# A change to a kernel

A Trainium2 kernel in raw Bass. Each change is traced through the code before it is run; then its result is given, and at the end why.

## The inputs

From the reference program:

~~~python
kernel_name = 'mk_xattn_ffn_d2_seqx_r8_d4d31c'
~~~

The reference program's inputs, by name, type and shape:

~~~text
x: float32 [16, 128, 128]
ctx_1024: float32 [16, 128, 128]
L0_xattn_Wq: float32 [128, 8]
L0_xattn_bq: float32 [8]
L0_xattn_Wout: float32 [128, 128]
L0_xattn_bout: float32 [128]
L0_ffn_fc1_A: float32 [32, 128, 64]
L0_ffn_fc1_B: float32 [32, 64, 512]
L0_ffn_fc2_A: float32 [32, 512, 64]
L0_ffn_fc2_B: float32 [32, 64, 128]
L0_ffn_fc1_logits: float32 [32]
L0_ffn_fc2_logits: float32 [32]
L1_xattn_Wq: float32 [128, 128]
L1_xattn_bq: float32 [128]
L1_xattn_Wk: float32 [128, 128]
L1_xattn_bk: float32 [128]
L1_xattn_Wv: float32 [128, 128]
L1_xattn_bv: float32 [128]
L1_xattn_Wo: float32 [128, 128]
L1_xattn_bo: float32 [128]
L1_ffn_w_r1: float32 [128, 32]
L1_ffn_b_r1: float32 [32]
L1_ffn_w_r2: float32 [32, 8]
L1_ffn_b_r2: float32 [8]
L1_ffn_w_h1: float32 [128, 32]
L1_ffn_b_h1: float32 [32]
L1_ffn_w_h2: float32 [32, 1]
L1_ffn_b_h2: float32 [1]
L1_ffn_expert_w1: float32 [8, 256, 64]
L1_ffn_expert_b1: float32 [8, 64]
L1_ffn_expert_w2: float32 [8, 64, 384]
L1_ffn_expert_b2: float32 [8, 384]
L1_ffn_w_s1: float32 [256, 64]
L1_ffn_b_s1: float32 [64]
L1_ffn_w_s2: float32 [64, 384]
L1_ffn_b_s2: float32 [384]
L1_ffn_shared_weight: float32 []
L1_ffn_w_f1: float32 [128, 256]
L1_ffn_b_f1: float32 [256]
L1_ffn_w_f2: float32 [256, 128]
L1_ffn_b_f2: float32 [128]
L1_ffn_integration_weight: float32 [128]
L1_ffn_mu: float32 [128]
~~~

## The kernel

This version passes the check below. Parts that the changes do not touch are left out, as marked.

~~~python
import numpy as np
import concourse.bass as bass
from concourse import mybir
from contextlib import ExitStack
B, S, D = 16, 128, 128
T = B * S
CH = 512
NCH = T // CH
BPC = CH // S
DH, HEADS = 8, 16
NF = S // 2 + 1
TOPK = int(2 * np.log(256))
PRIM, RANK, FF = 32, 64, 512
KC = PRIM * RANK // 128
FT = FF // 128
E, H, HT = 8, 64, 4
ITER = 2
EPS = 1e-5
NEG = -3.0e38
ORDER = (0, 7, 1, 2, 3, 4, 5, 6)
TILES = ((0, None), (1, 0), (1, 1), (2, 0), (2, 1), (3, 0), (3, 1))
NT = len(TILES)
PACK_A = [("wv", 128, D), ("wq8", 128, DH), ("bq8", 128, DH), ("log1", 128, PRIM), ("log2", 128, PRIM),
# ... lines 24 to 26 left out
VK = D + DH
VB = CH // VK
VG = -(-B // VB)
PACK_B = [("ew1", 128, 2 * E * H), ("ws1", 128, 4 * H), ("wq", 128, D), ("bq", 128, 1),
# ... lines 31 to 35 left out
PACK_C = [("ew2", 128, HT * 3 * D), ("ws2", 128, 3 * D), ("eb2", 128, 3 * D), ("bs2", 128, 3 * D)]
def columns(layout):
    at, out = 0, {}
    for name, rows, cols in layout:
        out[name] = (rows, at, cols)
        at += cols
    return out, at
def build(nc, d_xtok, d_xT, d_ctxT, d_packA, d_packB, d_packC, d_a1, d_b1, d_a2, d_b2, d_out):
    F, BF, U32 = mybir.dt.float32, mybir.dt.bfloat16, mybir.dt.uint32
    FR = mybir.dt.float32r
    ALU, ACT, AX = mybir.AluOpType, mybir.ActivationFunctionType, mybir.AxisListType
# ... lines 47 to 49 left out
    SCALE = 1.0 / float(np.sqrt(np.float32(D)))
    ctx = ExitStack()
    with ctx:
        def sb(name, shape, dt=F):
            return ctx.enter_context(nc.sbuf_tensor(name, shape, dt))
        sems = {}
        def sem(name):
            if name not in sems:
                sems[name] = ctx.enter_context(nc.semaphore(name))
            return sems[name]
# ... lines 60 to 73 left out
        PIECE = KC * 128
        ring_at = nc.sbuf_base
        ring = sb("ring", [128, 5 * PIECE])
        def b1_piece(i):
            return ring[:, i * PIECE:(i + 1) * PIECE].rearrange("p (k n) -> p k n", n=FF)
        def a2_piece(f):
            at = (f + 4) % 5
            return ring[:, at * PIECE:(at + 1) * PIECE].rearrange("p (k n) -> p k n", k=KC)
        KP = PIECE // FF
        def A(name, a=0, b=None):
            r, at, n = colA[name]
            return pA[0:r, at + a:at + (n if b is None else b)]
        def W(name, a=0, b=None):
            r, at, n = colB[name]
            return pB[0:r, at + a:at + (n if b is None else b)]
        ps = ctx.enter_context(nc.psum_tensor("ps", [128, 8 * CH], F))
        bank = [ps[:, i * CH:(i + 1) * CH] for i in range(8)]
# ... lines 91 to 140 left out
        xi = sb("xi", [128, T])
# ... lines 142 to 145 left out
        rt = sb("rt", [128, 7, B])
# ... lines 147 to 152 left out
        def C(name):
            r, at, n = colC[name]
            return ring[0:r, PC0 + at:PC0 + at + n]
        idx = ring[:, IDX0:IDX0 + T].bitcast(BF).rearrange("p (c a n) -> p c a n", c=NCH, a=2)
        m72 = xtok_f[:, 0:T // 2].bitcast(BF)
        cb = hB_f[:, :].rearrange("p (c a n) -> p c a n", c=NCH, a=2)
        onesb = sb("onesb", [128, CH], BF)
        bp_e = sb("bp_e", [128, 3 * D], BF)
        bp_s = sb("bp_s", [128, 3 * D], BF)
        piece = xtok_f[:, 0:9 * D].bitcast(BF).rearrange("p (q n) -> p q n", q=3)
        brem = ctxT[:, 2 * CH:2 * CH + 6 * D]
        iwh = sb("iwh", [128, 1])
        bh2h = sb("bh2h", [128, 1])
        half_col = sb("half_col", [128, 1])
        vT = a1_f
        hid_f = sb("hid", [128, HT * CH])
        hid = hid_f[:, :].rearrange("p (f n) -> p f n", f=HT)
        hs = wz[:, 2 * CH:3 * CH]
        hsh = sb("hsh", [128, 2, CH], FR)
        hm = (wz[:, 0:2 * CH].rearrange("p (k n) -> p k n", k=2),
              ring[:, IDX0 + T:IDX0 + T + 2 * CH].rearrange("p (k n) -> p k n", k=2))
        hm_even = sb("hm_even", [128, 2, NT, CH], FR)
# ... lines 175 to 180 left out
        def placed(name, cols, at):
            return nc.alloc_sbuf_tensor_at(name, [128, cols], FR, offset=at)[:, :]
        w1x_hi = placed("w1x_hi", W1C, b2_at)
        w1x_lo = placed("w1x_lo", W1C, pB_at + 4 * colB["ew1"][1])
        x_hi, x_lo = (placed(n, CH, xtok_at + 4 * (2 + i) * CH) for i, n in enumerate(("x_hi", "x_lo")))
        v_hi, v_lo = placed("v_hi", CH, b2_at + 4 * W1C), placed("v_lo", CH, pA_at)
        bg = kv[:, 0:6 * CH].rearrange("p (a k n) -> p a k n", a=2, k=3)
        ne = kv[:, 6 * CH:7 * CH]
        th = kv[:, 7 * CH:8 * CH]
# ... lines 190 to 193 left out
        rr = ctxT[:, 3 * CH:4 * CH]
        res = xT
        def ck(c):
            return slice(c * CH, (c + 1) * CH)
        ident = A("ident")
        block = ctx.enter_context(nc.Block())
        def hid_bank(s, j):
            return bank[(1, 0, 5, 0, 5)[j] if s == 0 else (6, 7)[j % 2]]
        def vk_bank(g):
            return bank[2 + g % 2][:, 0:VB * VK].rearrange("p (b n) -> p b n", b=VB)
        STEPS = ITER * NCH
        ALPHA, BETA, GATE = 0, 1, 2
        def parts(s):
            return (BETA, GATE) if s < NCH else (BETA, ALPHA, GATE)
        def group(s, i):
            return 2 * s + i if s < NCH else 2 * NCH + 3 * (s - NCH) + i
        def group_of(s, part):
            return group(s, parts(s).index(part))
        def owner(n):
            s = next(r for r in range(STEPS) if n < group(r, len(parts(r))))
            return s, parts(s)[n - group(s, 0)]
        LAST = group(STEPS - 1, 2)
        def group_ps(n):
            return ps[:, (n % 2) * 3 * CH:(n % 2 + 1) * 3 * CH].rearrange("p (k n) -> p k n", k=3)
        def masked(s):
            return hm_odd if s % 2 else hm_even
        SLOTS = NCH + 2
        LN = {("ffn", 0): 0, ("ffn", 1): 1}
# ... lines 222 to 226 left out
        def _(sp):
# ... lines 228 to 243 left out
            for c in range(NCH):
                sp.wait_ge(sem("res"), c + 1)
                sp.dma_start(d_out[:, ck(c)], res[:, ck(c)]).then_inc(sem("out"), 16)
            sp.wait_ge(sem("out"), 16 * NCH)
        @block.gpsimd
# ... lines 249 to 268 left out
        def _(act):
# ... lines 270 to 274 left out
            act.activation(cw[:, :, :], bank[1][0:NF, 0:2 * D].rearrange("p (a d) -> p a d", a=2),
                           ACT.Copy).then_inc(sem("cw"), 1)
            act.wait_ge(sem("wvo_ps"), 1)
            act.activation(A("wv"), bank[6][:, 0:D], ACT.Copy).then_inc(sem("wvo"), 1)
            for g in range(VG):
                b0, nb = g * VB, min(VB, B - g * VB)
# ... lines 281 to 288 left out
            act.wait_ge(sem("negmax"), 1)
            act.activation(ecor[:, 0, :], cor[:, 0, :], ACT.Exp, bias=red[:, 6:7]).then_inc(sem("ecor"), 1)
            act.wait_ge(sem("w1_ps"), 1)
            act.activation(w1[:, :], bank[6][:, :], ACT.Copy).then_inc(sem("w1"), 1)
            act.wait_ge(sem("y_ps"), 1)
            act.activation(yb[:, :], bank[4][:, 0:128], ACT.Identity, bias=A("bout")).then_inc(sem("yb"), 1)
            def ln_evac(which, c, dst):
                act.wait_ge(sem("zt_ps"), LN[which, c] + 1)
                act.activation(dst, bank[6][:, :], ACT.Copy).then_inc(sem("z"), 1)
            def z_ffn(c):
                if c >= 2:
                    act.wait_ge(sem("fh_ps"), FT * (c - 1))
                ln_evac("ffn", c, zT[:, c % 2, :])
            def z_att(c):
                if c >= 1:
                    act.wait_ge(sem("q_ps"), c)
                ln_evac("att", c, z3[:, :])
            def gelus(c, tiles):
                for f in tiles:
                    act.wait_ge(sem("fh_ps"), FT * c + f + 1)
                    if c >= 2:
                        act.wait_ge(sem("fo_ps"), c - 1)
                    act.activation(hB[:, c % 2, f, :], bank[2 + f % 2][:, :], ACT.Gelu_apprx_tanh)\
                        .then_inc(sem("fh"), 1)
            def q_evac(c):
                act.wait_ge(sem("q_ps"), c + 1)
                if c == 0:
                    act.wait_ge(sem("bqs"), 1)
                if c >= 2:
                    act.wait_ge(sem("s_ps"), c - 1)
                act.activation(qT[:, c % 2, :], bank[5][:, :], ACT.Identity, bias=bqs[:, 0:1], scale=SCALE)\
                    .then_inc(sem("q"), 1)
            def exps(c):
                act.wait_ge(sem("nmax"), c + 1)
                if c >= 2:
                    act.wait_ge(sem("pn"), c - 1)
                for j in range(BPC):
                    act.activation(prob[:, c % 2, j, :], bank[7][:, j * S:(j + 1) * S], ACT.Exp,
                                   bias=nmax[:, c % 2, j:j + 1], accum_out=psum_[:, c % 2, j:j + 1])\
                        .then_inc(sem("prob"), 1)
            def r1_gelu(c):
                act.wait_ge(sem("r1_ps"), c + 1)
                if c >= 2:
                    act.wait_ge(sem("lg_ps"), c - 1)
                act.activation(r1[0:32, c % 2, :], bank[4][0:32, :], ACT.Gelu, bias=W("br1"))\
                    .then_inc(sem("r1"), 1)
            def second_exp(c, n=1):
                act.wait_ge(sem("dl"), c + n)
                t = slice(c * BPC, (c + n) * BPC)
                act.activation(rt[:, 6, t], rt[:, 4, t], ACT.Exp).then_inc(sem("de"), 1)
            def expand_evac(c, ba, bb):
                if c == 0:
                    act.wait_ge(sem("bp"), 2)
                    act.wait_ge(sem("ew2_lo"), 2)
                for k in range(2):
                    act.wait_ge(sem("idx_ps"), 2 * c + k + 1)
                    act.activation(idx[:, c, k, :], bank[(ba, bb)[k]][:, :], ACT.Copy)\
                        .then_inc(sem("idx"), 1)
            def weights_evac(c, ba, bb):
                for k in range(2):
                    act.wait_ge(sem("c_ps"), 2 * c + k + 1)
                    act.activation(cb[:, c, k, :], bank[(ba, bb)[k]][:, :], ACT.Copy).then_inc(sem("cb"), 1)
            def hidden_gelus(s, tiles=range(HT + 1)):
                for j in tiles:
                    act.wait_ge(sem("hid_ps"), 5 * s + j + 1)
                    if j == HT:
                        if s >= 1:
                            act.wait_ge(sem("hsl"), s)
                        act.activation(hs, hid_bank(s, HT), ACT.Gelu, bias=W("bs1")).then_inc(sem("hs"), 1)
                    else:
                        if s >= 1:
                            act.wait_ge(sem("hm") if j else sem("hlo"), HT * (s - 1) + j + 1)
                        act.activation(hid[:, j, :], hid_bank(s, j), ACT.Gelu,
                                       bias=W("eb1", j, j + 1)).then_inc(sem("hid"), 1)
            z_ffn(0)
            gelus(0, (0, 1))
            act.wait_ge(sem("w2_ps"), 1)
            act.activation(w2[:, :, :], bank[7][:, :].rearrange("p (a d) -> p a d", a=FT), ACT.Copy)\
                .then_inc(sem("w2"), 1)
            gelus(0, (2, 3))
            z_ffn(1)
            for t in range(SLOTS):
# ... lines 371 to 392 left out
                if t == 0:
                    act.wait_ge(sem("in_C"), 16)
                    act.activation(ew2_hi[:, :], C("ew2"), ACT.Copy).then_inc(sem("ew2_hi"), 1)
                    act.activation(ws2_hi[:, :], C("ws2"), ACT.Copy).then_inc(sem("ew2_hi"), 1)
                if t == 1:
                    act.wait_ge(sem("in_B"), 16)
                    act.activation(swc[:, 0:1], W("sw"), ACT.Exp, scale=-1.0).then_inc(sem("swe"), 1)
                    act.activation(w1x_hi, pB[:, colB["ew1"][1]:colB["ew1"][1] + W1C], ACT.Copy)\
                        .then_inc(sem("w1x_hi"), 1)
# ... lines 402 to 404 left out
                    expand_evac(t - 3, 2, 3)
                if q:
                    ln_evac("rt", t - 2, xi[:, ck(t - 2)])
                if q:
                    r1_gelu(t - 2)
                if x and t < SLOTS - 1:
                    weights_evac(t - 3, 2, 3)
                if t == SLOTS - 2:
                    hidden_gelus(0, (0, 1))
            def refine1(s):
                for j in range(2):
                    act.wait_ge(sem("f1_ps"), 2 * s + j + 1)
                    if s >= 1:
                        act.wait_ge(sem("f2_ps"), s)
                    act.activation(fh[:, j, :], bank[7 - j], ACT.Gelu, bias=W("bf1", j, j + 1))\
                        .then_inc(sem("fhg"), 1)
            def halt1(s):
                act.wait_ge(sem("h1_ps"), s + 1)
                if s >= 1:
                    act.wait_ge(sem("h2_ps"), s)
                act.activation(h1, bank[7][0:32, :], ACT.Gelu, bias=W("bh1")).then_inc(sem("h1"), 1)
            def refine2(s):
                act.wait_ge(sem("h2_ps"), s + 1)
                if s >= 1:
                    act.wait_ge(sem("rr"), 2 * s)
                act.activation(th, bank[6], ACT.Tanh, bias=bh2h[:, 0:1], scale=0.5)\
                    .then_inc(sem("th"), 1)
            def squashed(s, part):
                n = group_of(s, part)
                act.wait_ge(sem("part_ps"), n + 1)
                if s >= 1:
                    act.wait_ge(sem("xn"), s)
                if part == BETA:
                    act.activation(bg[:, 0], group_ps(n), ACT.Softplus).then_inc(sem("squash"), 1)
                else:
                    out = al if part == ALPHA else bg[:, 1]
                    act.activation(out, group_ps(n), ACT.Tanh, scale=0.5).then_inc(sem("squash"), 1)
            def last_gate():
                n = group_of(STEPS - 1, GATE)
                for k in range(3):
                    act.wait_ge(sem("stream_ps"), k + 1)
                    act.activation(bg[:, 1, k], group_ps(n)[:, k, :], ACT.Tanh, scale=0.5)\
                        .then_inc(sem("stream"), 1)
            for s in range(STEPS):
                if s + 1 < STEPS:
                    hidden_gelus(s + 1)
                if s == 0:
                    second_exp(NCH - 2, 2)
                if s == 1:
                    weights_evac(NCH - 1, 7, 6)
                if s >= 2:
                    refine2(s - 2)
                squashed(s, BETA)
                if s >= 1:
                    refine1(s - 1)
                if s == 0:
                    expand_evac(NCH - 1, 7, 6)
                    weights_evac(NCH - 2, 7, 6)
                squashed(s, parts(s)[1])
                if s >= 1:
                    halt1(s - 1)
                if NCH <= s < STEPS - 1:
# ... lines 467 to 473 left out
        def _(dve):
            chain = [0]
            def link(ins):
                chain[0] += 1
                ins.then_inc(sem("dve_chain"), 1)
                dve.wait_ge(sem("dve_chain"), chain[0])
# ... lines 480 to 581 left out
            def ln_stats(which, c):
                n = LN[which, c]
                t = bank[n % 2]
                dve.wait_ge(sem("tok_ps"), n + 1)
                for j in range(BPC):
                    dve.bn_stats(lst[:, n % 2, j, :], t[:, j * D:(j + 1) * D]).then_inc(sem("lst"), 1)
                for j in range(BPC):
                    dve.wait_ge(sem("lst"), BPC * n + j + 1)
                    dve.bn_aggr(lmv[:, n % 2, j, :], lst[:, n % 2, j, :]).then_inc(sem("lmv"), 1)
                dve.wait_ge(sem("lmv"), BPC * (n + 1))
                dve.tensor_scalar(lve[:, n % 2, :], lmv[:, n % 2, :, 1], EPS, None, ALU.add)\
                    .then_inc(sem("lve"), 1)
            def ln_scale(which, c):
                n = LN[which, c]
                t = bank[n % 2]
                dve.wait_ge(sem("lrs"), n + 1)
                if n >= 2:
                    dve.wait_ge(sem("zt_ps"), n - 1)
                for j in range(BPC):
                    dve.tensor_scalar(ztok[:, n % 2, j, :], t[:, j * D:(j + 1) * D], lmv[:, n % 2, j, 0:1],
                                      lrs[:, n % 2, j:j + 1], ALU.subtract, ALU.mult)\
                        .then_inc(sem("ztok"), 1)
            def ffn_add(c):
                dve.wait_ge(sem("fo_ps"), c + 1)
                dve.tensor_tensor(xT[:, ck(c)], bank[4][:, :], xT[:, ck(c)], ALU.add)\
                    .then_inc(sem("x2"), 1)
            def att_max(c):
                dve.wait_ge(sem("s_ps"), c + 1)
                dve.tensor_reduce(nmax[:, c % 2, :], bank[7][:, :].rearrange("p (b k) -> p b k", b=BPC),
                                  AX.X, ALU.max, negate=True).then_inc(sem("nmax"), 1)
            def att_norm(c):
                dve.wait_ge(sem("prob"), BPC * (c + 1))
                link(dve.reciprocal(prec[:, c % 2, :], psum_[:, c % 2, :]))
                if c >= 2:
                    dve.wait_ge(sem("pt_ps"), c - 1)
                dve.tensor_tensor(pn[:, c % 2], prob[:, c % 2],
                                  prec[:, c % 2, :].unsqueeze(2).to_broadcast([128, BPC, S]), ALU.mult)\
                    .then_inc(sem("pn"), 1)
            def att_pt(c):
                dve.wait_ge(sem("pt_ps"), c + 1)
                if c >= 2:
                    dve.wait_ge(sem("o_ps"), c - 1)
                dve.tensor_copy(pT[:, c % 2], bank[5][:, :].rearrange("p (b k) -> p b k", b=BPC))\
                    .then_inc(sem("pT"), 1)
            def att_add(c):
                dve.wait_ge(sem("o_ps"), c + 1)
                dve.scalar_tensor_tensor(xT[:, ck(c)], bank[7][:, :], bvo[:, 0:1], xT[:, ck(c)],
                                         ALU.add, ALU.add).then_inc(sem("x3"), 1)
            def route(c):
                t = slice(c * BPC, (c + 1) * BPC)
                iota = W("iota").unsqueeze(1).to_broadcast([128, BPC, E])
                def spread(i):
                    return rt[:, i, t].unsqueeze(2).to_broadcast([128, BPC, E])
                dve.wait_ge(sem("lg_ps"), c + 1)
                dve.tensor_copy(lg[:, t, :], bank[4][:, 0:BPC * E].rearrange("p (b e) -> p b e", b=BPC))\
                    .then_inc(sem("lg"), 1)
                dve.wait_ge(sem("lg"), c + 1)
                link(dve.tensor_reduce(rt[:, 0, t], lg[:, t, :], AX.X, ALU.max))
                link(dve.tensor_tensor(eq[:, :, :], lg[:, t, :], spread(0), ALU.is_equal))
                link(dve.tensor_tensor(eq[:, :, :], eq[:, :, :], iota, ALU.mult))
                link(dve.tensor_reduce(rt[:, 1, t], eq[:, :, :], AX.X, ALU.min))
                link(dve.tensor_tensor(eq[:, :, :], iota, spread(1), ALU.is_equal))
                link(dve.scalar_tensor_tensor(lg[:, t, :], eq[:, :, :], NEG, lg[:, t, :], ALU.mult, ALU.add))
                link(dve.tensor_reduce(rt[:, 2, t], lg[:, t, :], AX.X, ALU.max))
                dve.tensor_tensor(rt[:, 4, t], rt[:, 2, t], rt[:, 0, t], ALU.subtract).then_inc(sem("dl"), 1)
                link(dve.tensor_tensor(eq[:, :, :], lg[:, t, :], spread(2), ALU.is_equal))
                link(dve.tensor_tensor(eq[:, :, :], eq[:, :, :], iota, ALU.mult))
                link(dve.tensor_reduce(rt[:, 3, t], eq[:, :, :], AX.X, ALU.min))
                dve.tensor_tensor(tif[:, t, 0], rt[:, 1, t], rt[:, 3, t], ALU.min).then_inc(sem("tif"), 1)
                dve.tensor_tensor(tif[:, t, 1], rt[:, 1, t], rt[:, 3, t], ALU.max).then_inc(sem("tif"), 1)
                link(dve.tensor_tensor(rt[:, 5, t], rt[:, 1, t], rt[:, 3, t], ALU.is_lt))
            def weigh(c, n=1):
# ... lines 654 to 666 left out
            def slot_masks(c):
                dve.wait_ge(sem("idx"), 2 * c + 2)
                for k in range(2):
                    p = slice(64 * k, 64 * k + 64)
                    dve.tensor_scalar(m72[p, ck(c)], idx[p, c, k, :], W("bias_expert")[p], None, ALU.is_equal)\
                        .then_inc(sem("m72"), 1)
            def kept(s, j):
                c = s % NCH
                dve.wait_ge(sem("hid"), HT * s + j + 1)
                if j == 0:
                    dve.wait_ge(sem("idx"), 2 * (c + 1))
                    for k in range(2):
                        p = slice(64 * k, 64 * k + 64)
                        dve.scalar_tensor_tensor(hid[p, 0, :], idx[p, c, k, :], W("tile_expert", 0, 1)[p],
                                                 hid[p, 0, :], ALU.is_equal, ALU.mult)\
                            .then_inc(sem("hm" if k else "hm_half"), 1)
                else:
                    if s >= 1 or j == 3:
                        dve.wait_ge(sem("hlo"), HT * s + (0, -1, 2)[j - 1])
                    dve.scalar_tensor_tensor(hm[j % 2], idx[:, c, :, :], W("tile_expert", j, j + 1),
                                             hid[:, j, :].unsqueeze(1).to_broadcast([128, 2, CH]),
                                             ALU.is_equal, ALU.mult).then_inc(sem("hm"), 1)
            def lower(s, j):
                out = masked(s)
                dve.wait_ge(sem("hm"), HT * s + j + 1)
                if j == 0:
                    dve.wait_ge(sem("hm_half"), s + 1)
                    if s >= 2:
                        dve.wait_ge(sem("part_ps"), group(s - 1, 0))
                dve.tensor_copy(out[:, 0, 2 * j - 1:2 * j + 1, :] if j else out[:, 0, 0, :],
                                hm[j % 2] if j else hid[:, 0, :]).then_inc(sem("hhi"), 1)
                dve.wait_ge(sem("hhi"), HT * s + j + 1)
                if j:
                    i = slice(2 * j - 1, 2 * j + 1)
                    dve.tensor_tensor(out[:, 1, i, :], hm[j % 2], out[:, 0, i, :].bitcast(F), ALU.subtract)\
                        .then_inc(sem("hlo"), 1)
                else:
                    dve.tensor_tensor(out[:, 1, 0, :], hid[:, 0, :], out[:, 0, 0, :].bitcast(F), ALU.subtract)\
                        .then_inc(sem("hlo"), 1)
            def state_split(s):
                c = s % NCH
                if s >= 1:
                    dve.wait_ge(sem("hid_ps"), 5 * s)
                if s >= NCH:
                    dve.wait_ge(sem("xi"), c + 1)
                dve.tensor_copy(x_hi, xi[:, ck(c)]).then_inc(sem("xhi"), 1)
                if s >= NCH:
                    dve.wait_ge(sem("v1"), c + 1)
                    dve.tensor_copy(v_hi, vT[:, ck(c)]).then_inc(sem("vhi"), 1)
                dve.wait_ge(sem("xhi"), s + 1)
                dve.tensor_tensor(x_lo, xi[:, ck(c)], x_hi.bitcast(F), ALU.subtract).then_inc(sem("xlo"), 1)
                if s >= NCH:
                    dve.wait_ge(sem("vhi"), c + 1)
                    dve.tensor_tensor(v_lo, vT[:, ck(c)], v_hi.bitcast(F), ALU.subtract).then_inc(sem("vlo"), 1)
            def hidden_masked(s, next_state):
                kept(s, 0)
                kept(s, 1)
                if s == 1:
# ... lines 725 to 727 left out
                    state_split(s + 1)
                lower(s, 0)
                lower(s, 1)
                kept(s, 3)
                lower(s, 2)
                shared_halves(s)
                lower(s, 3)
            def shared_halves(s):
                dve.wait_ge(sem("hs"), s + 1)
                if s >= 2:
                    dve.wait_ge(sem("part_ps"), group(s - 1, 0))
                dve.tensor_copy(hsh[:, s % 2, :], hs).then_inc(sem("hsu"), 1)
                dve.wait_ge(sem("hsu"), s + 1)
                dve.tensor_tensor(hsh[64:128, s % 2, :], hs[64:128, :], hsh[64:128, s % 2, :].bitcast(F),
                                  ALU.subtract).then_inc(sem("hsl"), 1)
            ln_stats("ffn", 0)
            ln_scale("ffn", 0)
            def consts():
                dve.wait_ge(sem("in_B"), 16)
                dve.tensor_scalar(bqs[:, :], W("bq"), SCALE, None, ALU.mult).then_inc(sem("bqs"), 1)
                dve.tensor_scalar(iwh[:, :], W("iw"), 0.5, None, ALU.mult).then_inc(sem("consts"), 1)
                dve.tensor_scalar(bh2h[:, :], W("bh2"), 0.5, None, ALU.mult).then_inc(sem("consts"), 1)
            def shared_share():
                dve.wait_ge(sem("swe"), 1)
                link(dve.tensor_scalar(swc[:, 1:2], swc[:, 0:1], 1.0, None, ALU.add))
                link(dve.reciprocal(swc[:, 2:3], swc[:, 1:2]))
                link(dve.tensor_scalar(swc[:, 3:4], swc[:, 2:3], -1.0, 1.0, ALU.mult, ALU.add))
            def bias_parts():
                for name, sel, out in (("eb2", "sel_e", bp_e), ("bs2", "sel_s", bp_s)):
                    link(dve.tensor_copy(piece[:, 0, 0:3 * D], C(name)))
                    link(dve.tensor_tensor(brem[:, 0:3 * D], C(name), piece[:, 0, 0:3 * D], ALU.subtract))
# ... lines 759 to 765 left out
                    dve.scalar_tensor_tensor(out[:, :], piece[:, 2, 0:3 * D], W(sel, 2, 3), out[:, :],
                                             ALU.mult, ALU.add).then_inc(sem("bp"), 1)
                    dve.wait_ge(sem("bp"), 2 if name == "bs2" else 1)
            consts()
            ln_stats("ffn", 1)
            ln_scale("ffn", 1)
            for t in range(SLOTS):
# ... lines 773 to 805 left out
                if t == 2:
                    shared_share()
                    dve.wait_ge(sem("w1x_hi"), 1)
                    dve.tensor_tensor(w1x_lo, pB[:, colB["ew1"][1]:colB["ew1"][1] + W1C],
                                      w1x_hi.bitcast(F), ALU.subtract).then_inc(sem("w1x_lo"), 1)
                if a:
                    att_pt(t - 1)
                if t == 3:
                    dve.wait_ge(sem("z"), LN["rt", 0] + 1)
                    state_split(0)
                if f:
# ... lines 817 to 822 left out
                    ln_scale("att", t)
            kept(0, 2)
            lower(0, 1)
            kept(0, 3)
            state_split(1)
            lower(0, 2)
            shared_halves(0)
            lower(0, 3)
            route(NCH - 1)
            dve.wait_ge(sem("consts"), 2)
            def stepped(s):
                c, it2 = s % NCH, s >= NCH
                x, v = xi[:, ck(c)], vT[:, ck(c)]
                def thrice(a):
                    return a.unsqueeze(1).to_broadcast([128, 3, CH])
                link(dve.tensor_scalar(ne, x, W("mu"), -1.0, ALU.subtract, ALU.mult))
                dve.wait_ge(sem("squash"), group_of(s, BETA) + 1)
                if it2:
                    link(dve.tensor_tensor(bg[:, 0], bg[:, 0], thrice(ne), ALU.mult))
                    dve.wait_ge(sem("squash"), group_of(s, ALPHA) + 1)
                    link(dve.scalar_tensor_tensor(al, al, 1.0, thrice(v), ALU.add, ALU.mult))
                    link(dve.scalar_tensor_tensor(al, al, 0.5, bg[:, 0], ALU.mult, ALU.add))
                    link(dve.tensor_tensor(al[:, 1:3], al[:, 1:3], cb[:, c], ALU.mult))
                    if s == STEPS - 1:
                        return
                    dve.wait_ge(sem("squash"), group_of(s, GATE) + 1)
                    link(dve.scalar_tensor_tensor(bg[:, 1], bg[:, 1], 1.0, al, ALU.add, ALU.mult))
                    both = bg[:, 1]
                    link(dve.scalar_tensor_tensor(both[:, 0], both[:, 0], swc[:, 2:3], both[:, 1],
                                                  ALU.mult, ALU.add))
                    link(dve.tensor_tensor(both[:, 0], both[:, 0], both[:, 2], ALU.add))
                else:
                    dve.wait_ge(sem("squash"), group_of(s, GATE) + 1)
                    dve.wait_ge(sem("cb"), 2 * (c + 1))
                    link(dve.tensor_tensor(bg[:, 0, 1:3], bg[:, 0, 1:3], cb[:, c], ALU.mult))
                    link(dve.scalar_tensor_tensor(bg[:, 1], bg[:, 1], 1.0, bg[:, 0], ALU.add, ALU.mult))
                    link(dve.scalar_tensor_tensor(bg[:, :, 0], bg[:, :, 0], swc[:, 2:3], bg[:, :, 1],
                                                  ALU.mult, ALU.add))
                    link(dve.tensor_tensor(bg[:, :, 0], bg[:, :, 0], bg[:, :, 2], ALU.add))
                    dve.tensor_tensor(v, bg[:, 0, 0], ne, ALU.mult).then_inc(sem("v1"), 1)
                    link(dve.tensor_tensor(bg[:, 1, 0], bg[:, 1, 0], ne, ALU.mult))
                if s >= 1:
                    dve.wait_ge(sem("h1_ps"), s)
                dve.scalar_tensor_tensor(xn, bg[:, 1, 0], 0.05, x, ALU.mult, ALU.add).then_inc(sem("xn"), 1)
# ... lines 867 to 872 left out
                        .then_inc(sem("gated"), 1)
                    dve.wait_ge(sem("gated"), k + 1)
                    if k == 1:
                        link(dve.scalar_tensor_tensor(g[:, 0], g[:, 0], swc[:, 2:3], g[:, 1], ALU.mult, ALU.add))
                        link(dve.scalar_tensor_tensor(g[:, 0], g[:, 0], 0.05, x, ALU.mult, ALU.add))
                dve.wait_ge(sem("h1_ps"), s)
                dve.scalar_tensor_tensor(xn, g[:, 2], 0.05, g[:, 0], ALU.mult, ALU.add).then_inc(sem("xn"), 1)
            def refine(s):
                c = s % NCH
                dve.wait_ge(sem("f2_ps"), s + 1)
                if s >= 1:
                    dve.wait_ge(sem("xi"), s)
                dve.tensor_scalar(rr, bank[7], W("bf2"), iwh[:, 0:1], ALU.add, ALU.mult).then_inc(sem("rr"), 1)
                dve.wait_ge(sem("rr"), 2 * s + 1)
                dve.wait_ge(sem("th"), s + 1)
                dve.scalar_tensor_tensor(rr, th, 1.0, rr, ALU.add, ALU.mult).then_inc(sem("rr"), 1)
                dve.wait_ge(sem("rr"), 2 * s + 2)
                dve.tensor_tensor(xi[:, ck(c)], xi[:, ck(c)], rr, ALU.add).then_inc(sem("xi"), 1)
                if s >= NCH:
                    dve.wait_ge(sem("xi"), s + 1)
                    dve.tensor_tensor(res[:, ck(c)], xi[:, ck(c)], xT[:, ck(c)], ALU.add)\
                        .then_inc(sem("res"), 1)
            for s in range(STEPS):
                if s >= 1:
                    stepped(s - 1)
                if s >= 2:
# ... lines 899 to 908 left out
        def _(pe):
            def mm(out, lhsT, rhs, start=True, stop=True):
                return pe.matmul(out, lhsT, rhs, start=start, stop=stop)
# ... lines 912 to 931 left out
            for c in range(NCH):
                if c >= 2:
                    pe.wait_ge(sem("k"), c - 1)
                if c == 1:
                    pe.wait_ge(sem("bvo"), 1)
                mm(bank[6 + c % 2][:, :], A("wk"), ctxT[:, ck(c)]).then_inc(sem("k_ps"), 1)
            pe.wait_ge(sem("in_x"), 16)
            for b in range(B):
                last = mm(bank[0][:, b * DH:(b + 1) * DH], xT[:, b * S:(b + 1) * S], A("wq8"))
            last.then_inc(sem("q8_ps"), 1)
            def compose_w1(i):
                pe.wait_ge(sem(f"in_b1_{i}"), 16)
                for k in range(i * KP, (i + 1) * KP):
                    last = mm(bank[6][:, :], a1[:, k, :], b1_piece(i)[:, k % KP, :],
                              start=k == 0, stop=k == KC - 1)
                last.then_inc(sem("w1_ps" if i == KC // KP - 1 else "w1_piece"), 1)
            pe.wait_ge(sem("a1s"), 1)
            pe.wait_ge(sem("k"), NCH)
# ... lines 950 to 964 left out
            def compose_w2(f):
                pe.wait_ge(sem(f"in_a2_{f}"), 16)
                for k in range(KC):
                    last = mm(bank[7][:, f * D:(f + 1) * D], a2_piece(f)[:, k, :], b2[:, k, :],
                              start=k == 0, stop=k == KC - 1)
                if f == FT - 1:
                    last.then_inc(sem("w2_ps"), 1)
            def ln_tok(which, c, ready):
                n = LN[which, c]
                pe.wait_ge(sem(ready), c + 1)
                if n >= 2:
                    pe.wait_ge(sem("ztok"), BPC * (n - 1))
                for j in range(BPC):
                    t = c * BPC + j
                    last = pe.transpose(bank[n % 2][:, j * 128:(j + 1) * 128], xT[:, t * 128:(t + 1) * 128],
                                        ident)
                last.then_inc(sem("tok_ps"), 1)
            def ln_zt(which, c):
                n = LN[which, c]
                pe.wait_ge(sem("ztok"), BPC * (n + 1))
                if n == 0:
                    pe.wait_ge(sem("w1"), 1)
                else:
                    pe.wait_ge(sem("z"), n)
                for j in range(BPC):
                    last = pe.transpose(bank[6][:, j * 128:(j + 1) * 128], ztok[:, n % 2, j, :], ident)
                last.then_inc(sem("zt_ps"), 1)
            def ffn_up(c, tiles):
                pe.wait_ge(sem("z"), LN["ffn", c] + 1)
                for f in tiles:
                    n = FT * c + f
                    if n >= 2:
                        pe.wait_ge(sem("fh"), n - 1)
                    mm(bank[2 + f % 2][:, :], w1[:, f * 128:(f + 1) * 128], zT[:, c % 2, :])\
                        .then_inc(sem("fh_ps"), 1)
            def ffn_down(c, tiles):
                if c >= 1:
                    pe.wait_ge(sem("x2"), c)
                if c >= 3:
                    pe.wait_ge(sem("lg"), c - 2)
                for f in tiles:
                    pe.wait_ge(sem("fh"), FT * c + f + 1)
                    last = mm(bank[4][:, :], w2[:, f, :], hB[:, c % 2, f, :],
                              start=f == 0, stop=f == FT - 1)
                if f == FT - 1:
                    last.then_inc(sem("fo_ps"), 1)
            def q_proj(c):
                pe.wait_ge(sem("z"), LN["att", c] + 1)
                if c >= 1:
                    pe.wait_ge(sem("pT"), c)
                mm(bank[5][:, :], W("wq"), z3[:, :]).then_inc(sem("q_ps"), 1)
            def scores(c):
                pe.wait_ge(sem("q"), c + 1)
                if c >= 1:
                    pe.wait_ge(sem("x3"), c)
                for j in range(BPC):
                    b = c * BPC + j
                    last = mm(bank[7][:, j * S:(j + 1) * S], qT[:, c % 2, j * S:(j + 1) * S],
                              kT[:, b * S:(b + 1) * S])
                last.then_inc(sem("s_ps"), 1)
            def probs_t(c):
                pe.wait_ge(sem("pn"), c + 1)
                for j in range(BPC):
                    last = pe.transpose(bank[5][:, j * S:(j + 1) * S], pn[:, c % 2, j, :], ident)
                last.then_inc(sem("pt_ps"), 1)
            def att_v(c):
                pe.wait_ge(sem("pT"), c + 1)
                for j in range(BPC):
                    b = c * BPC + j
                    last = mm(bank[7][:, j * S:(j + 1) * S], vtok[:, b, :], pT[:, c % 2, j, :])
                last.then_inc(sem("o_ps"), 1)
            def router1(c):
                pe.wait_ge(sem("z"), LN["rt", c] + 1)
                pe.wait_ge(sem("x2"), min(c + 3, NCH))
                if c >= 1:
                    pe.wait_ge(sem("lg"), c)
                mm(bank[4][0:32, :], W("wr1"), xi[:, ck(c)]).then_inc(sem("r1_ps"), 1)
            def router2(c):
                pe.wait_ge(sem("r1"), c + 1)
                for j in range(BPC):
                    last = mm(bank[4][:, j * E:(j + 1) * E], r1[:, c % 2, j * 128:(j + 1) * 128], W("wr2"))
                last.then_inc(sem("lg_ps"), 1)
            def expand(c, ba, bb):
                pe.wait_ge(sem("tif"), 2 * c + 2)
                for k in range(2):
                    for j in range(BPC):
                        t = c * BPC + j
                        last = pe.transpose(bank[(ba, bb)[k]][:, j * 128:(j + 1) * 128],
                                            tif[:, t, k:k + 1].to_broadcast([128, 128]), ident)
                    last.then_inc(sem("idx_ps"), 1)
            def expand_weights(c, ba, bb):
                pe.wait_ge(sem("cf2"), 2 * (min(c, NCH - 2) + 1))
                for k in range(2):
                    pe.wait_ge(sem("idx"), 2 * c + k + 1)
                    for j in range(BPC):
                        t = c * BPC + j
                        last = pe.transpose(bank[(ba, bb)[k]][:, j * 128:(j + 1) * 128],
                                            cf2[:, k, t:t + 1].to_broadcast([128, 128]), ident)
                    last.then_inc(sem("c_ps"), 1)
            def hidden(s, tiles=range(HT + 1)):
# ... lines 1065 to 1069 left out
                for j in tiles:
# ... lines 1071 to 1075 left out
                    elif s == 0:
                        pe.wait_ge(sem("ztok"), BPC * (LN[("rt", NCH - 2) if j else ("att", NCH - 1)] + 1))
                    elif s == 2:
                        pe.wait_ge(sem("cb"), 2 * (NCH - 1))
# ... lines 1080 to 1088 left out
                    if it2:
# ... lines 1090 to 1092 left out
                        last = mm(out, w1x_hi[:, w], v_lo, start=False)
                    last.then_inc(sem("hid_ps"), 1)
            pe.wait_ge(sem("cw"), 1)
            pe.wait_ge(sem("v"), VG)
# ... lines 1097 to 1174 left out
            pe.wait_ge(sem("ew2_lo"), 2)
            def controls(s, part, between=None):
                c = s % NCH
                n = group_of(s, part)
                o = slice(part * D, (part + 1) * D)
                sh, lo, hi = (bank[3 * (n % 2) + k] for k in range(3))
                top, bot = slice(0, 64), slice(64, 128)
                m = masked(s)
                h = hsh[:, s % 2, :]
                def weights(w, j):
                    return w[:, j * 3 * D + part * D:j * 3 * D + (part + 1) * D]
                if n >= 2:
                    pe.wait_ge(sem("squash"), n - 1)
                pe.wait_ge(sem("m72"), 2 * (c + 1))
                pe.wait_ge(sem("hsl"), s + 1)
                pe.wait_ge(sem("hlo"), HT * s + 1)
                w_hi, w_lo = weights(ew2_hi, 0), weights(ew2_lo, 0)
                mm(lo, bp_e[top, o], m72[top, ck(c)], stop=False)
                mm(hi, bp_e[bot, o], m72[bot, ck(c)], stop=False)
                mm(lo, w_hi[top, :], m[top, 0, 0, :], start=False, stop=False)
                mm(hi, w_hi[bot, :], m[bot, 0, 0, :], start=False, stop=False)
                mm(lo, w_lo[top, :], m[top, 0, 0, :], start=False, stop=False)
                mm(hi, w_lo[bot, :], m[bot, 0, 0, :], start=False, stop=False)
                mm(lo, w_hi[top, :], m[top, 1, 0, :], start=False, stop=False)
                mm(hi, w_hi[bot, :], m[bot, 1, 0, :], start=False, stop=False)
                mm(sh, ws2_lo[top, o], h[top, :], stop=False)
                mm(sh, bp_s[top, o], onesb[top, :], start=False, stop=False)
                last = mm(sh, ws2_hi[:, o], h, start=False)
                if n == LAST:
                    last.then_inc(sem("stream_ps"), 1)
                for i in (1, 3, 5, 2, 4, 6) if n == LAST else range(1, NT):
                    j, k = TILES[i]
                    if i == 4 and between:
                        between()
                    pe.wait_ge(sem("hlo"), HT * s + j + 1)
                    out = hi if k else lo
                    mm(out, weights(ew2_hi, j), m[:, 0, i, :], start=False, stop=False)
                    mm(out, weights(ew2_lo, j), m[:, 0, i, :], start=False, stop=False)
                    last = mm(out, weights(ew2_hi, j), m[:, 1, i, :], start=False, stop=j == HT - 1)
                    if n == LAST and j == HT - 1:
                        last.then_inc(sem("stream_ps"), 1)
                if n != LAST:
                    last.then_inc(sem("part_ps"), 1)
            def refine_a(s):
                pe.wait_ge(sem("xn"), s + 1)
                for j in range(2):
                    if s >= 1:
                        pe.wait_ge(sem("th" if j else "rr"), s if j else 2 * s - 1)
                    else:
                        pe.wait_ge(sem("cb"), 2 * NCH - 1 + j)
                    mm(bank[7 - j], W("wf1", j * 128, (j + 1) * 128), xn).then_inc(sem("f1_ps"), 1)
            def halt_a(s):
                pe.wait_ge(sem("fhg"), 2 * s + 1)
                mm(bank[7][0:32, :], W("wh1"), xn).then_inc(sem("h1_ps"), 1)
            def refine_b(s):
                pe.wait_ge(sem("fhg"), 2 * s + 2)
                pe.wait_ge(sem("h1"), s + 1)
                if s + 3 < STEPS:
                    pe.wait_ge(sem("hid"), HT * (s + 4))
                for j in range(2):
                    last = mm(bank[7], W("wf2", j * 128, (j + 1) * 128), fh[:, j, :],
                              start=j == 0, stop=j == 1)
                last.then_inc(sem("f2_ps"), 1)
                if s + 3 < STEPS:
                    pe.wait_ge(sem("hs"), s + 4)
                mm(bank[6], W("wh2").to_broadcast([32, 128]), h1).then_inc(sem("h2_ps"), 1)
            for s in range(STEPS):
                if s + 1 < STEPS:
                    hidden(s + 1)
                if s >= 2:
                    refine_b(s - 2)
                def weights_3():
                    pe.wait_ge(sem("hid"), 3 * HT)
                    pe.wait_ge(sem("hs"), 3)
                    expand_weights(NCH - 1, 7, 6)
                def weights_2():
                    pe.wait_ge(sem("idx"), 2 * NCH)
                    expand_weights(NCH - 2, 7, 6)
                def halt():
                    halt_a(s - 1)
                controls(s, BETA, weights_3 if s == 1 else None)
                if s == 0:
                    pe.wait_ge(sem("hid"), 2 * HT)
                    pe.wait_ge(sem("hs"), 2)
                    expand(NCH - 1, 7, 6)
                else:
                    refine_a(s - 1)
                controls(s, parts(s)[1], halt if s else weights_2)
                if s == STEPS - 1:
                    refine_b(s - 1)
                if s >= NCH:
                    controls(s, GATE)
            refine_a(STEPS - 1)
            halt_a(STEPS - 1)
            refine_b(STEPS - 1)
def kernel(**inputs):
# ... lines 1271 to 1274 left out
    def col(a, rows=128):
        return np.ascontiguousarray(a.reshape(-1, rows).T)
    def rep(a):
        return np.ascontiguousarray(np.broadcast_to(a.reshape(1, -1), (128, a.size)))
# ... lines 1279 to 1290 left out
    def thrice(a, starts):
        out = np.zeros((128, a.shape[1]), f32)
        for start in starts:
            for q in range(3):
                out[start + q * a.shape[0]:start + (q + 1) * a.shape[0]] = a
        return out
    def halves(a):
        return np.concatenate([a, a], axis=-1)
# ... lines 1299 to 1311 left out
        bs1=col(halves(x("b_s1"))),
# ... lines 1313 to 1316 left out
        iw=col(x("integration_weight")), mu=col(x("mu")), sw=rep(x("shared_weight")))
    def pack(layout):
        at, total = columns(layout)
        out = np.zeros((128, total), f32)
        for name, (rows, a, cols) in at.items():
            out[0:rows, a:a + cols] = parts[name]
        return out
    def rows(a):
        return np.ascontiguousarray(a.reshape(KC, 128, -1).transpose(1, 0, 2))
# ... lines 1326 to 1337 left out
    args = [nc.dram_tensor(k, a.shape, mybir.dt.from_np(a.dtype), kind="ExternalInput").ap()
            for k, a in arrays.items()]
    out = nc.dram_tensor("outT", (D, T), mybir.dt.float32, kind="ExternalOutput").ap()
# ... lines 1341 to 1345 left out
~~~

## The check

Each version is built for the chip and then run in the instruction-level simulator with its race detector on. The run must end, and the outputs must be finite and agree with the reference within bounds. A version can fail by a data race, a semaphore race, a deadlock, NaN or inf, wrong values, a read of memory that it has not written, or a refusal by the build. The simulator fills memory that was never written with NaN and refuses most reads of bytes that still belong to an earlier tile.

## Change 1, to the kernel above

~~~diff
--- before.py
+++ after.py
@@ -162,6 +162,7 @@
         piece = xtok_f[:, 0:9 * D].bitcast(BF).rearrange("p (q n) -> p q n", q=3)
         brem = ctxT[:, 2 * CH:2 * CH + 6 * D]
         iwh = sb("iwh", [128, 1])
+        bfi = sb("bfi", [128, 1])
         bh2h = sb("bh2h", [128, 1])
         half_col = sb("half_col", [128, 1])
         vT = a1_f
@@ -355,6 +356,10 @@
                         if s >= 1:
                             act.wait_ge(sem("hsl"), s)
                         act.activation(hs, hid_bank(s, HT), ACT.Gelu, bias=W("bs1")).then_inc(sem("hs"), 1)
+                        if s >= 2:
+                            act.wait_ge(sem("part_ps"), group(s - 1, 0))
+                        act.activation(hsh[:, s % 2, :], hid_bank(s, HT), ACT.Gelu, bias=W("bs1"))\
+                            .then_inc(sem("hsu"), 1)
                     else:
                         if s >= 1:
                             act.wait_ge(sem("hm") if j else sem("hlo"), HT * (s - 1) + j + 1)
@@ -411,6 +416,15 @@
                     weights_evac(t - 3, 2, 3)
                 if t == SLOTS - 2:
                     hidden_gelus(0, (0, 1))
+            def state_high(s):
+                c = s % NCH
+                act.wait_ge(sem("hid_ps"), 5 * s)
+                if s >= NCH:
+                    act.wait_ge(sem("xi"), c + 1)
+                act.activation(x_hi, xi[:, ck(c)], ACT.Copy).then_inc(sem("xhi"), 1)
+                if s >= NCH:
+                    act.wait_ge(sem("v1"), c + 1)
+                    act.activation(v_hi, vT[:, ck(c)], ACT.Copy).then_inc(sem("vhi"), 1)
             def refine1(s):
                 for j in range(2):
                     act.wait_ge(sem("f1_ps"), 2 * s + j + 1)
@@ -424,16 +438,26 @@
                     act.wait_ge(sem("h2_ps"), s)
                 act.activation(h1, bank[7][0:32, :], ACT.Gelu, bias=W("bh1")).then_inc(sem("h1"), 1)
             def refine2(s):
+                act.wait_ge(sem("f2_ps"), s + 1)
+                if s >= 1:
+                    act.wait_ge(sem("xi"), s)
+                act.activation(rr, bank[7], ACT.Identity, bias=bfi[:, 0:1], scale=iwh[:, 0:1])\
+                    .then_inc(sem("rr"), 1)
                 act.wait_ge(sem("h2_ps"), s + 1)
-                if s >= 1:
-                    act.wait_ge(sem("rr"), 2 * s)
                 act.activation(th, bank[6], ACT.Tanh, bias=bh2h[:, 0:1], scale=0.5)\
                     .then_inc(sem("th"), 1)
             def squashed(s, part):
                 n = group_of(s, part)
-                act.wait_ge(sem("part_ps"), n + 1)
                 if s >= 1:
                     act.wait_ge(sem("xn"), s)
+                if part == BETA:
+                    if s >= NCH:
+                        act.wait_ge(sem("xi"), s % NCH + 1)
+                    else:
+                        act.wait_ge(sem("z"), LN["rt", s] + 1)
+                    act.activation(ne, xi[:, ck(s % NCH)], ACT.Identity, bias=W("mu"), scale=-1.0)\
+                        .then_inc(sem("ne"), 1)
+                act.wait_ge(sem("part_ps"), n + 1)
                 if part == BETA:
                     act.activation(bg[:, 0], group_ps(n), ACT.Softplus).then_inc(sem("squash"), 1)
                 else:
@@ -445,6 +469,7 @@
                     act.wait_ge(sem("stream_ps"), k + 1)
                     act.activation(bg[:, 1, k], group_ps(n)[:, k, :], ACT.Tanh, scale=0.5)\
                         .then_inc(sem("stream"), 1)
+            act.wait_ge(sem("consts"), 3)
             for s in range(STEPS):
                 if s + 1 < STEPS:
                     hidden_gelus(s + 1)
@@ -454,6 +479,8 @@
                     weights_evac(NCH - 1, 7, 6)
                 if s >= 2:
                     refine2(s - 2)
+                if s + 2 < STEPS:
+                    state_high(s + 2)
                 squashed(s, BETA)
                 if s >= 1:
                     refine1(s - 1)
@@ -707,12 +734,8 @@
                 c = s % NCH
                 if s >= 1:
                     dve.wait_ge(sem("hid_ps"), 5 * s)
-                if s >= NCH:
-                    dve.wait_ge(sem("xi"), c + 1)
-                dve.tensor_copy(x_hi, xi[:, ck(c)]).then_inc(sem("xhi"), 1)
-                if s >= NCH:
-                    dve.wait_ge(sem("v1"), c + 1)
-                    dve.tensor_copy(v_hi, vT[:, ck(c)]).then_inc(sem("vhi"), 1)
+                if s < 2:
+                    dve.tensor_copy(x_hi, xi[:, ck(c)]).then_inc(sem("xhi"), 1)
                 dve.wait_ge(sem("xhi"), s + 1)
                 dve.tensor_tensor(x_lo, xi[:, ck(c)], x_hi.bitcast(F), ALU.subtract).then_inc(sem("xlo"), 1)
                 if s >= NCH:
@@ -734,9 +757,6 @@
                 lower(s, 3)
             def shared_halves(s):
                 dve.wait_ge(sem("hs"), s + 1)
-                if s >= 2:
-                    dve.wait_ge(sem("part_ps"), group(s - 1, 0))
-                dve.tensor_copy(hsh[:, s % 2, :], hs).then_inc(sem("hsu"), 1)
                 dve.wait_ge(sem("hsu"), s + 1)
                 dve.tensor_tensor(hsh[64:128, s % 2, :], hs[64:128, :], hsh[64:128, s % 2, :].bitcast(F),
                                   ALU.subtract).then_inc(sem("hsl"), 1)
@@ -746,6 +766,7 @@
                 dve.wait_ge(sem("in_B"), 16)
                 dve.tensor_scalar(bqs[:, :], W("bq"), SCALE, None, ALU.mult).then_inc(sem("bqs"), 1)
                 dve.tensor_scalar(iwh[:, :], W("iw"), 0.5, None, ALU.mult).then_inc(sem("consts"), 1)
+                dve.tensor_scalar(bfi[:, :], W("bf2"), W("iw"), 0.5, ALU.mult, ALU.mult).then_inc(sem("consts"), 1)
                 dve.tensor_scalar(bh2h[:, :], W("bh2"), 0.5, None, ALU.mult).then_inc(sem("consts"), 1)
             def shared_share():
                 dve.wait_ge(sem("swe"), 1)
@@ -829,13 +850,13 @@
             shared_halves(0)
             lower(0, 3)
             route(NCH - 1)
-            dve.wait_ge(sem("consts"), 2)
+            dve.wait_ge(sem("consts"), 3)
             def stepped(s):
                 c, it2 = s % NCH, s >= NCH
                 x, v = xi[:, ck(c)], vT[:, ck(c)]
                 def thrice(a):
                     return a.unsqueeze(1).to_broadcast([128, 3, CH])
-                link(dve.tensor_scalar(ne, x, W("mu"), -1.0, ALU.subtract, ALU.mult))
+                dve.wait_ge(sem("ne"), s + 1)
                 dve.wait_ge(sem("squash"), group_of(s, BETA) + 1)
                 if it2:
                     link(dve.tensor_tensor(bg[:, 0], bg[:, 0], thrice(ne), ALU.mult))
@@ -879,14 +900,9 @@
                 dve.scalar_tensor_tensor(xn, g[:, 2], 0.05, g[:, 0], ALU.mult, ALU.add).then_inc(sem("xn"), 1)
             def refine(s):
                 c = s % NCH
-                dve.wait_ge(sem("f2_ps"), s + 1)
-                if s >= 1:
-                    dve.wait_ge(sem("xi"), s)
-                dve.tensor_scalar(rr, bank[7], W("bf2"), iwh[:, 0:1], ALU.add, ALU.mult).then_inc(sem("rr"), 1)
-                dve.wait_ge(sem("rr"), 2 * s + 1)
+                dve.wait_ge(sem("rr"), s + 1)
                 dve.wait_ge(sem("th"), s + 1)
-                dve.scalar_tensor_tensor(rr, th, 1.0, rr, ALU.add, ALU.mult).then_inc(sem("rr"), 1)
-                dve.wait_ge(sem("rr"), 2 * s + 2)
+                link(dve.scalar_tensor_tensor(rr, th, 1.0, rr, ALU.add, ALU.mult))
                 dve.tensor_tensor(xi[:, ck(c)], xi[:, ck(c)], rr, ALU.add).then_inc(sem("xi"), 1)
                 if s >= NCH:
                     dve.wait_ge(sem("xi"), s + 1)
@@ -1219,7 +1235,7 @@
                 pe.wait_ge(sem("xn"), s + 1)
                 for j in range(2):
                     if s >= 1:
-                        pe.wait_ge(sem("th" if j else "rr"), s if j else 2 * s - 1)
+                        pe.wait_ge(sem("th" if j else "rr"), s)
                     else:
                         pe.wait_ge(sem("cb"), 2 * NCH - 1 + j)
                     mm(bank[7 - j], W("wf1", j * 128, (j + 1) * 128), xn).then_inc(sem("f1_ps"), 1)
@@ -1236,7 +1252,7 @@
                               start=j == 0, stop=j == 1)
                 last.then_inc(sem("f2_ps"), 1)
                 if s + 3 < STEPS:
-                    pe.wait_ge(sem("hs"), s + 4)
+                    pe.wait_ge(sem("hsu"), s + 4)
                 mm(bank[6], W("wh2").to_broadcast([32, 128]), h1).then_inc(sem("h2_ps"), 1)
             for s in range(STEPS):
                 if s + 1 < STEPS:
@@ -1245,7 +1261,7 @@
                     refine_b(s - 2)
                 def weights_3():
                     pe.wait_ge(sem("hid"), 3 * HT)
-                    pe.wait_ge(sem("hs"), 3)
+                    pe.wait_ge(sem("hsu"), 3)
                     expand_weights(NCH - 1, 7, 6)
                 def weights_2():
                     pe.wait_ge(sem("idx"), 2 * NCH)
@@ -1255,7 +1271,7 @@
                 controls(s, BETA, weights_3 if s == 1 else None)
                 if s == 0:
                     pe.wait_ge(sem("hid"), 2 * HT)
-                    pe.wait_ge(sem("hs"), 2)
+                    pe.wait_ge(sem("hsu"), 2)
                     expand(NCH - 1, 7, 6)
                 else:
                     refine_a(s - 1)
~~~

### Trace

1. Hunks in order.
   - New `bfi` [128,1].
   - `hidden_gelus`, j == HT: a second Gelu writes `hsh[:, s % 2]` and increments `hsu`, with a `part_ps` wait for s >= 2.
   - New ACT `state_high` writes `x_hi` and `v_hi` (`xhi`, `vhi`).
   - `refine2` now writes `rr` from bank 7.
   - `squashed` writes `ne` (new `ne` semaphore) before the `part_ps` wait.
   - ACT waits `consts` 3. The loop calls `state_high(s + 2)`.
   - DVE `state_split` keeps the high copy only for s < 2. `shared_halves` loses its copy and `part_ps` wait. `consts` gains `bfi`.
   - `stepped` waits `ne`. `refine` drops its first op, and `rr` now counts once per step.
   - PE: `refine_a` waits `rr >= s`; three `hs` waits become `hsu`.

2. Arithmetic.
   - Old `ne` is (x - mu) * -1; new is -1 * x + mu, equal.
   - Old `rr` is (ps + bf2) * 0.5iw; new is ps * iwh + bfi, where bfi = bf2 * iw * 0.5, equal.
   - `hsh` high was a rounded copy of `hs`; now it is the same Gelu of the same bank, written directly as FR. DVE subtracts it from `hs` on rows 64 to 127, giving the same remainder.
   - FR output from ACT already occurs with `w1x_hi`.

3. Operands. ScalarE may read PSUM, and ACTIVATE takes per-partition scale and bias pointers, so `scale=iwh[:, 0:1]` on `bank[7]` is legal. `tensor_scalar` for `bfi` has one pointer scalar and one immediate. `W("mu")` lies in `pB`, and ACT has waited `in_B` at t == 1. The growth of SBUF is one column; the total cannot be formed from the printed lines.

4. `consts`: DVE increments it three times, and both ACT and DVE wait for 3. That covers `iwh`, `bfi` and `bh2h` before `refine2(0)`.

5. Does bank 6 get overwritten before the second Gelu reads it? For s = 0 the bank is 5. `controls(0, GATE)` with n = 1 writes banks 3 to 5, but it waits `hsl >= 1`, which follows `hsu` 1. For s = 1, `expand` waits `hsu` 2. For s = 2, `weights_3` waits `hsu` 3; at s = 2, `refine_b(0)` waits `hsu` 4 before bank 6. The last is `refine_b(4)` waiting `hsu` 8, which covers hidden step 7. All closed. The waits inside `hidden` are partly left out.

6. Can `hsh` be overwritten early? At ACT loop s, `hidden_gelus(s + 1)` waits `part_ps >= group(s, 0)`. For s = 1 that is 2, so both groups of step 0 are read. For s = 6 it is group(6,0) = 8 + 6 = 14, covering step 5. The DVE subtraction of the same slot precedes those controls through `hsl`. Does the wait deadlock? For the first iteration's steps ACT already waited for those groups in `squashed` of loop s - 1. For steps 4 to 6 the gate call is left out, but of the `squash` count the PE groups need only n - 1, so for the last group of a step the earlier BETA has sufficed for that wait. No cycle. `hs` itself is still guarded by `hsl >= s`.

7. `state_high(2)` at loop 0: it waits `hid_ps` 10, which `hidden_gelus(1)` has just met. Chunk 2 of `xi` came from ACT's `ln_evac("rt", 2)`; PE `router1(2)` waited for that `z`, and PE issues `hidden(1)` later with matmuls completing in order. The read of `xi` is ordered. Old `x_hi` readers: PE hidden(1) is finished, and DVE's `x_lo` subtraction must precede it through `xlo`; the wait lies in the part of `hidden` left out, which has to guard reading `x_lo`.

8. `xhi` is now incremented by two engines. DVE gives 1 and 2 before the step loop; ACT gives 3 only after `hid_ps` 10, which depends on state 1. DVE waits 3 in `state_split(2)`. The increments are ordered by that chain.

9. Middle trip, s = 2: `state_high(4)` waits `xi >= 1` and `v1 >= 1`. `refine(0)` on DVE needs `rr` 1 and `th` 1, both issued by `refine2(0)` just before. DVE reaches it after `stepped(1)`, whose `squash` values came in ACT loop 1. The old `state_split(4)` had the same `xi` need on DVE, so `refine(0)` must stand ahead of it there. Last trip, s = 5: `state_high(7)` waits `xi >= 4` and `v1 >= 4`, from `refine(3)` and `stepped(3)`. No cycle.

10. `rr` and `th`. ACT overwrites both in `refine2(s)` after `xi >= s`, that is after `refine(s - 1)` read `th` and used `rr`. This replaces the removed `rr >= 2 * s`. On bank 7, `refine_a(s)` waits `rr >= s`, so `refine2(s - 1)` has read it; `th >= s` guards bank 6. In PE loop s, `refine_b(s - 2)` issues `f2_ps` and `h2_ps` using gelus ACT has already done, so `refine2(s - 2)` can start. DVE's in-place `rr` write is joined by `link` before the `xi` add. Earlier `brem` data there was finished before `bp` 2, which ACT awaited in `expand_evac(0)`.

11. `ne` moved ahead of `part_ps`. Does it land on live `kv` data? It is columns 6 * CH to 7 * CH. At s = 0 ACT has met `hid_ps` 10, and PE issued every `att_v` before `hidden(1)`, so the attention reads are done. For s >= 1 the wait `xn >= s` comes first; DVE reads `ne` in `stepped(s - 1)` ahead of the `xn` instruction. The `v` product carries only `v1`, but the following `link` waits on a later DVE instruction, and VectorE is strict FIFO, so it is finished.

12. Which `xi` does `ne` read? For s = 4 it waits `xi >= 1`, for s = 7 `xi >= 4`: the refined chunk. For s < 4 it waits `z`. The later overwrite by `refine(s)` follows `stepped(s)`, which waits `ne >= s + 1`. At s = 7, `stepped(7)` waits 8 and ACT gives 8.

13. `last_stepped` and ACT's tail are partly left out. The tail's `refine2(7)` needs `xi >= 7` from `refine(6)`, where formerly it needed both `rr` increments of that same call, so nearly the same point.

14. No fault was found. The riskiest new access is ACT's early write of `ne` over attention storage; it is closed by `act.wait_ge(sem("hid_ps"), 5 * s + j + 1)` at 10 in `hidden_gelus(1)`. The forecast is a pass, with residual risk in the omitted waits.

Verdict before the run: it passes the check (chance of passing: 85 in 100).

### Result

The version passed the check.

## Why change 1 passed

A near version deadlocked:

~~~text
DeadlockException: Deadlock detected!
simulate(): machine quiescent with 17 timeline(s) still parked — deadlock:
  Core 0: DVE waits for ACT, ACT waits for DVE.
  Core 0: DVE is stuck at I-1478 (EventSemaphore, just before kernel.py:904): rr (Sem194) is 0 and must be >= 1. ACT I-421 (Activation, kernel.py:444) would add 1, but comes 2 instructions after I-417, where ACT is stuck; 7 more instructions would add to it.
  Core 0: ACT is stuck at I-417 (Activation, kernel.py:424): xi (Sem190) is 0 and must be >= 1. DVE I-1481 (TensorTensor, kernel.py:905) would add 1, but comes 2 instructions after I-1478, where DVE is stuck; 7 more instructions would add to it.
[cut]
~~~

From that version to this one:

~~~diff
--- before.py
+++ after.py
@@ -470,9 +470,8 @@
                     act.activation(bg[:, 1, k], group_ps(n)[:, k, :], ACT.Tanh, scale=0.5)\
                         .then_inc(sem("stream"), 1)
+            act.wait_ge(sem("consts"), 3)
             for s in range(STEPS):
                 if s + 1 < STEPS:
                     hidden_gelus(s + 1)
-                if s + 2 < STEPS:
-                    state_high(s + 2)
                 if s == 0:
                     second_exp(NCH - 2, 2)
@@ -481,4 +480,6 @@
                 if s >= 2:
                     refine2(s - 2)
+                if s + 2 < STEPS:
+                    state_high(s + 2)
                 squashed(s, BETA)
                 if s >= 1:
@@ -850,5 +851,5 @@
             lower(0, 3)
             route(NCH - 1)
-            dve.wait_ge(sem("consts"), 2)
+            dve.wait_ge(sem("consts"), 3)
             def stepped(s):
                 c, it2 = s % NCH, s >= NCH
~~~

The easiest place to break is the order of `state_high(s + 2)` and `refine2(s - 2)` on ACT. In loop 2, `state_high(4)` waits for `xi` >= 1, since c = 0. That count comes only from DVE's `refine(0)`, which first waits for `rr` >= 1 and `th` >= 1. After the change both of those come from ACT's `refine2(0)`. The line that keeps this right is `refine2(s - 2)`, standing ahead of `state_high(s + 2)`. The last use also fits: loop 5 calls `refine2(3)` and then `state_high(7)`, which waits for `xi` >= 4.

The near version called `state_high(s + 2)` directly after `hidden_gelus(s + 1)`, before `refine2(s - 2)`. Its message shows the cycle. ACT is parked at I-417 for `xi` >= 1, and DVE at I-1478 for `rr` >= 1. ACT's I-421 would give `rr`, but it comes behind I-417. DVE's I-1481 would give `xi`, but it comes behind I-1478. In the kernel before the change DVE itself made the first `rr` write and also held the `xi` wait of `state_split(4)`, so no such `xi` wait stood ahead of `refine2(0)` on ACT in the printed code.

The rule comes from the code and the message: a wait stops everything behind it in the same instruction stream. The `consts` lines play no part in the cycle, because `consts` reaches 3 in either version.

The trace in hindsight. The forecast was right. Step 9 decided it: it put `refine2(0)` before `state_high(4)` and checked `xi` >= 1 and `xi` >= 4. Step 14 named the early `ne` write as the riskiest access instead, although the near version broke on the order in step 9. Step 5 (waits inside `hidden`), step 6 (the gate call), step 7 (the guard on `x_lo`, and where `router1(2)` is issued), step 9 (where the old `state_split(4)` stood), step 11 (where every `att_v` is issued) and step 13 (the tail) rested on left-out lines. The pass settles these doubts for the check; the chip is not run.

To carry over. When a producer and a waiting consumer move from one engine to another, check on the new engine that no wait placed ahead of the producer needs a value derived from it, trying the first trip where both calls are active.
